# A change to a kernel

A Trainium2 kernel in raw Bass. Each change is traced through the code before it is run; then its result is given, and at the end why.

## The inputs

From the reference program:

~~~python
kernel_name = 'mk_macaron_d1_jaxref_r2_a7ff87'
~~~

The reference program's inputs, by name, type and shape:

~~~text
L0_attn_x: float32 [1, 4096, 1024]
L0_attn_W_in: float32 [2048, 1024]
L0_attn_conv_w: float32 [1024, 4]
L0_attn_conv_b: float32 [1024]
L0_attn_W_xproj: float32 [96, 1024]
L0_attn_W_dt: float32 [1024, 64]
L0_attn_b_dt: float32 [1024]
L0_attn_A_log: float32 [1024, 16]
L0_attn_Dskip: float32 [1024]
L0_attn_W_out: float32 [1024, 1024]
L0_ffn_weight: float32 [1024, 1024]
L0_ffn_bias: float32 [1024]
~~~

## The kernel

This version passes the check below. Parts that the changes do not touch are left out, as marked.

~~~python
from contextlib import ExitStack
import concourse.bass as bass
from concourse import mybir
ALU = mybir.AluOpType
ACT = mybir.ActivationFunctionType
AX_X = mybir.AxisListType.X
F32 = mybir.dt.float32
F16 = mybir.dt.float16
I32 = mybir.dt.int32
RADD = bass.bass_isa.ReduceOp.add
RABSMAX = bass.bass_isa.ReduceOp.absmax
P = 128
L, D = 4096, 1024
NS = 16
R = 64
G = D // P
HALF = 512
T1 = 512
C1 = L // T1
TT1 = T1 // P
# ... lines 21 to 23 left out
XS = 512.0
WS = 8192.0
EXPONENT = 0x7F800000
TINY = 1e-30
EPS = 1e-5
EPS_FFN = 1e-10
ROUND = 1.5 * 2.0 ** 23
def wait(eng, sem, count):
    if isinstance(count, int) and count <= 0:
        return
    eng.wait_ge(sem, count)
def wait_alone(eng, sem, count):
# ... lines 36 to 148 stand in the diff
    ins.then_inc(chain, 1)
    wait(dve, chain, k * 2 + 1)
# ... lines 151 to 155 left out
    nc.vector.tensor_scalar(vn[:, 1:2], mv[:, 0:1], -1.0, None, ALU.mult).then_inc(ready, 1)
def row_scale(pool, nc, vn, minus_half, sn, ready, chain, done, used, k):
    wait(pool, ready, k + 1)
    wait(pool, used, k)
# ... lines 160 to 166 stand in the diff
        wx = sb("wx", [P, G, R + 2 * NS])
        wdt = sb("wdt", [R, D])
        half_bias = sb("half_bias", [P, D])
        conv_w = sb("conv_w", [P, G, 4])
# ... lines 171 to 176 stand in the diff
        xt = sb("xt", [P, 2, G, P], F16)
        xz = [sb(f"xz{i}", [P, 2, 2, G, T2], F16) for i in range(2)]
        up = [sb(f"up{i}", [P, T1 + 3]) for i in range(2)]
        acc = [sb(f"acc{i}", [P, T1]) for i in range(2)]
# ... lines 181 to 196 stand in the diff
        sn = [small[:, 32:34], small[:, 34:36]]
        minus_half = consts["minus_half"]
        def bank(name, shape=(P, HALF)):
            return ctx.enter_context(nc.psum_tensor(name, list(shape), F32))
        p_tr = [bank(f"p_tr{i}") for i in range(2)]
        p_ffn = [bank(f"p_ffn{i}") for i in range(2)]
# ... lines 203 to 208 stand in the diff
        ln_chain = [sem(f"ln{i}_chain") for i in range(2)]
        stats_ready = [sem(f"stats{i}_ready") for i in range(2)]
        pow_done = [sem(f"pow{i}_done") for i in range(2)]
        scale_ready = [sem(f"scale{i}_ready") for i in range(2)]
        xn_done = [sem(f"xn{i}_done") for i in range(2)]
        tr_full = [sem(f"tr_full{i}") for i in range(2)]
        hi_done = [sem(f"hi_done{i}") for i in range(2)]
# ... lines 216 to 222 left out
        ud_done, y0_stored = sem("ud_done"), [sem(f"y0_stored{i}") for i in range(2)]
        b_stored, ct_stored = sem("b_stored"), sem("ct_stored")
        abs_done, exp_done, ln_done = sem("abs_done"), sem("exp_done"), sem("ln_done")
        sp_chain, dt_done, dtu_done = sem("softplus_chain"), sem("dt_done"), sem("dtu_done")
# ... lines 227 to 242 left out
            return v % 2, d * NU + v // 2 + 1
# ... lines 244 to 249 stand in the diff
            for j in range(TT1):
                step(-1, 1, j, True, False, False)
            for j in range(TT1):
# ... lines 253 to 265 left out
        with nc.Block() as block:
            @block.sync
            def _(sp):
                loads = [(wx[:], ins["W_xproj"].rearrange("(g p) m -> p g m", p=P)), (wdt[:], ins["W_dt"]),
                         (half_bias[:], ins["bias"].partition_broadcast(P)),
                         (conv_w[:], ins["conv_w"].rearrange("(g p) k -> p g k", p=P)),
                         (conv_b[:], ins["conv_b"].rearrange("(g p) -> p g", p=P)),
                         (dt_b[:], ins["b_dt"].rearrange("(g p) -> p g", p=P)),
                         (dskip[:], ins["Dskip"].rearrange("(g p) -> p g", p=P))]
                def load_x(k, b, row):
# ... lines 276 to 286 stand in the diff
                            wait_alone(sp, s_free[v % 2], d * NU + v // 2 + 1)
                            sp.dma_start(dram["b"][bass.ds(d * 2, 2)].rearrange("h n t -> n h t"),
                                         xdbl[R:R + NS, :].rearrange("n (h t) -> n h t", h=2)).then_inc(b_stored, 16)
                        if kind == "c":
                            wait_alone(sp, s_free[v % 2], d * NU + v // 2 + 1)
                            with nc.allow_non_contiguous_dma(reason="64 bytes a token"):
                                sp.dma_start(dram["ct"][bass.ds(d * T1, T1), :].rearrange("(t p) n -> p t n", p=P),
                                             ct[:]).then_inc(ct_stored, 16)
# ... lines 295 to 301 stand in the diff
                            for name, tile in (("dt", dt), ("dtu", dtu)):
                                sp.dma_start(dram[name][bass.ds(d * 2, 2), :, g].rearrange("h p t -> p h t"),
                                             tile[g % 2][:].rearrange("p (h t) -> p h t", h=2)
                                             ).then_inc(dt_stored[g % 2], 16)
                def step(i, par, j, f_on, u_on, s_on):
                    f, k = i + 1, (i + 1) * TT1 + j
                    if s_on:
                        s_stores(i - 1, j, 0)
                        s_stores(i - 1, j, 1)
                    if f_on:
                        wait_alone(sp, x1_done, k * 2 + 2)
# ... lines 313 to 318 stand in the diff
                    if f_on and j == TT1 - 1:
# ... lines 320 to 326 left out
                for b in range(2):
                    sp.wait_ge(x1_stored[b], 16 * (L // P) // 2)
# ... lines 329 to 347 stand in the diff
                        wait(pool, x_loaded[j % 2], ((i + 1) * 2 + j // 2 + 1) * 16)
                        wait(pool, x1_stored[j % 2], ((i + 1) * 2 + j // 2) * 16)
                        wait(pool, xn_done[1], k - 1)
                        if isinstance(k, int) and k == 0:
                            pool.wait_ge(const_done, 1)
                        nc.gpsimd.tensor_tensor(x1[j % 2][:], xin[j % 2][:], half_bias[:], ALU.add).then_inc(xb_done, 1)
# ... lines 354 to 359 stand in the diff
                    if f_on:
                        row_scale(pool, nc, vn[1], minus_half, sn[1], stats_ready[1], pow_done[1],
                                  scale_ready[1], xn_done[1], k)
                    if s_on:
                        s_work(i - 1, 1 - par, j, 2)
                        s_work(i - 1, 1 - par, j, 3)
                drive(pool, step, prologue)
            @block.scalar
            def _(act):
                def normalise(n, src, k):
                    wait(act, scale_ready[n], k + 1)
                    wait(act, tr_full[1], k * 2 - 1 + n)
                    nc.scalar.activation(xn[n][:], src, ACT.Identity, bias=sn[n][:, 1:2],
                                         scale=sn[n][:, 0:1]).then_inc(xn_done[n], 1)
                def high(n, k, dst, b):
                    wait(act, tr_full[b], k * 2 + n + 1)
                    nc.scalar.activation(dst, p_tr[b][:].rearrange("p (g t) -> p g t", g=4), ACT.Copy).then_inc(hi_done[b], 1)
                def u_work(i, g):
# ... lines 378 to 380 left out
                    nc.scalar.activation(up[g % 2][:, 3:3 + T1], p_u[g % 2][:], ACT.Copy,
                                         scale=consts["u_scale"]).then_inc(up_done, 1)
                def silu(i, par, g):
                    q = i * G + g
                    wait(act, conv_done, q + 1)
                    if g == 0:
                        wait(act, dtu_done, (i - 1) * G)
                        wait(act, ud_done, (i - 1) * G)
                    nc.scalar.activation(u[par][:, g, :], acc[g % 2][:], ACT.Silu).then_inc(silu_done, 1)
                def s_work(d, j, phase):
                    for v, kind, g in s_units(j, phase, "xd"):
                        if kind == "x":
# ... lines 393 to 396 left out
                            nc.scalar.activation(xdbl[:], p_s[v % 2][0:R + 2 * NS, :], ACT.Copy).then_inc(s_free[v % 2], 1)
                        if kind == "d":
# ... lines 399 to 416 stand in the diff
                    before = (i if j else i - 1, (2 * j - 1) % G)
# ... lines 418 to 423 left out
                    if s_on:
                        s_work(i - 1, j, 0)
# ... lines 426 to 431 stand in the diff
                        s_work(i - 1, j, 2)
                    if f_on:
                        normalise(1, x1[j % 2][:], k)
# ... lines 435 to 450 left out
            def _(dve):
                def low(n, k, src_hi, dst, b):
                    wait(dve, hi_done[b], k * 2 + n + 1)
                    nc.vector.tensor_tensor(dst, p_tr[b][:].rearrange("p (g t) -> p g t", g=4), src_hi,
                                            ALU.subtract).then_inc(tr_split[b], 1)
                def conv(i, g):
# ... lines 457 to 462 left out
                    nc.vector.tensor_scalar(dst[:], src[:, 0:T1], conv_w[:, g, 0:1], conv_b[:, g:g + 1],
                                            ALU.mult, ALU.add).then_inc(conv_chain, 1)
                    for tap in (1, 2):
                        wait(dve, conv_chain, q * 4 + 1 + tap)
                        nc.vector.scalar_tensor_tensor(out=dst[:], in0=src[:, tap:tap + T1], scalar=conv_w[:, g, tap:tap + 1],
                                                       in1=dst[:], op0=ALU.mult, op1=ALU.add).then_inc(conv_chain, 1)
                    nc.vector.tensor_copy(halo[:, g, :], src[:, T1:T1 + 3])
                    wait(dve, conv_chain, q * 4 + 4)
                    nc.vector.scalar_tensor_tensor(out=dst[:], in0=src[:, 3:3 + T1], scalar=conv_w[:, g, 3:4],
                                                   in1=dst[:], op0=ALU.mult, op1=ALU.add).then_inc(conv_done, 1)
                def s_work(d, dpar, j, phase):
                    for v, kind, g in s_units(j, phase, "cy") + s_units_before(j, phase):
                        q = d * G + g
                        if kind == "c":
                            wait(dve, s_full[v % 2], d * NU + v // 2 + 1)
                            wait(dve, ct_stored, d * 16)
                            nc.vector.tensor_copy(ct[:], p_s[v % 2][:, 0:TT1 * P].rearrange(
                                "p (t n) -> p t n", t=TT1)[:, :, R + NS:R + 2 * NS]).then_inc(s_free[v % 2], 1)
                        if kind == "y":
                            wait(dve, s_full[v % 2], d * NU + v // 2 + 1)
                            wait(dve, y0_stored[g // 2 % 2], (d * 2 + g // 4) * 16)
                            nc.vector.tensor_copy(y0[g // 2 % 2][:, :, (g % 2) * P:(g % 2 + 1) * P],
                                                  p_s[v % 2][:].rearrange("p (t n) -> p t n", t=TT1)).then_inc(s_free[v % 2], 1)
                            if g + 2 < G:
                                times_dskip(d, dpar, g + 2)
# ... lines 488 to 514 stand in the diff
                    if f_on:
                        for b in range(2):
                            low(0, k, xt[:, 0, 4 * b:4 * b + 4, :], xt[:, 1, 4 * b:4 * b + 4, :], b)
                    if f_on:
                        if not last(k):
                            wait(dve, x_loaded[(j + 1) % 2], (f * 2 + (j + 1) // 2 + 1) * 16)
                            row_stats(dve, nc, xin[(j + 1) % 2], stats[0], mv[0], vn[0], small[:, 40:41], ln_chain[0],
# ... lines 522 to 527 stand in the diff
                    if f_on:
                        wait(dve, xb_done, k + 1)
                        for h in range(2):
                            wait(dve, ffn_full, k * 2 + h + 1)
                            nc.vector.scalar_tensor_tensor(out=x1[j % 2][:, h * HALF:(h + 1) * HALF], in0=p_ffn[h][:],
                                                           scalar=consts["ffn_scale"],
                                                           in1=x1[j % 2][:, h * HALF:(h + 1) * HALF],
                                                           op0=ALU.mult, op1=ALU.add).then_inc(x1_done, 1)
# ... lines 536 to 540 left out
                    if f_on:
                        for b in range(2):
                            hi, lo = (xz[1 - par][:, a, j // 2, 4 * b:4 * b + 4, (j % 2) * P:(j % 2 + 1) * P] for a in range(2))
# ... lines 544 to 553 left out
            def _(pe):
# ... lines 555 to 562 left out
                def ffn(k):
                    wait(pe, x1_done, k * 2)
# ... lines 565 to 570 stand in the diff
                                                      start=(g == 0 and a == 0), stop=(g == G - 1 and a == 1))
# ... lines 572 to 582 left out
                def s_work(d, dpar, j, phase):
                    for v, kind, g in s_units(j, phase):
# ... lines 585 to 590 stand in the diff
                                                      start=(q == 0), stop=(q == G - 1))
# ... lines 592 to 602 left out
                            mm = nc.tensor.matmul(ps[:], wdt[:, g * P:(g + 1) * P], xdbl[0:R, :], start=True, stop=True)
# ... lines 604 to 610 stand in the diff
                        s_work(i - 1, 1 - par, j, 0)
# ... lines 612 to 619 left out
                    if u_on:
# ... lines 621 to 626 stand in the diff
                    if s_on:
# ... lines 628 to 631 left out
def second_pass(nc, sem, ins, tern, consts, ident, split_dram, dram, out):
    with ExitStack() as ctx:
        def sb(name, shape, dt=F32):
            return ctx.enter_context(nc.sbuf_tensor(name, shape, dt))
# ... lines 636 to 641 left out
        dtu = [sb(f"dtu_{i}", [P, G, T2]) for i in range(2)]
# ... lines 643 to 654 left out
        small = sb("small2", [P, 48])
        stats, mv, vn, sn = small[:, 0:12], small[:, 12:14], small[:, 14:16], small[:, 16:18]
        gs = [small[:, 20 + 8 * t:28 + 8 * t] for t in range(TT2)]
        def banks(name, n, shape=(P, HALF)):
            return [ctx.enter_context(nc.psum_tensor(f"{name}{i}", list(shape), F32)) for i in range(n)]
# ... lines 660 to 662 left out
        const_loaded, w_loaded, a_done, bias_done = (sem(n) for n in ("const_loaded2", "w2_loaded", "a_done", "bias2_done"))
# ... lines 664 to 675 left out
        tok_chain, tok_scale, y_scaled, hi_done = (sem(n) for n in ("tok_chain", "tok_scale", "y_scaled", "hi2_done"))
# ... lines 677 to 692 left out
        def base(i):
# ... lines 694 to 712 left out
        with nc.Block() as block:
            @block.sync
            def _(sp):
# ... lines 716 to 725 left out
                def load_y(c, par):
# ... lines 727 to 729 left out
                    for t in range(TT2):
                        sp.dma_start(y[par][t][:], dram["y0"][bass.ds(c * T2 + t * P, P), :]).then_inc(y_loaded[par], 16)
# ... lines 732 to 800 left out
                    nc.gpsimd.tensor_tensor(carry[:, n, :], h[n % 2][:, :, T2 - 1], consts["one"].to_broadcast([P, G]),
                                            ALU.mult).then_inc(carry_done, 1)
# ... lines 803 to 884 left out
                def normalise(i, c, t):
                    wait(act, scale_ready, c * TT2 + t + 1)
                    if not (isinstance(i, int) and i == 1 and t == 0):
                        b, m = place(i if t else i - 1, "n", 1 - t, 1)
                        wait(act, g_full[b], m + 1)
                    nc.scalar.activation(xn[:], x1[t][:], ACT.Identity, bias=sn[:, 1:2], scale=sn[:, 0:1]).then_inc(xn_done, 1)
# ... lines 891 to 917 left out
            def _(dve):
# ... lines 919 to 946 left out
                def low(i, kind, t):
                    before = {("t", 0): 0, ("t", 1): 2, ("n", 0): 4, ("n", 1): 6}[kind, t]
                    for x in range(2):
                        b, m = place(i, kind, t, x)
                        wait(dve, hi_done, (i - 1) * 8 + before + x + 1)
                        nc.vector.tensor_tensor(tokt[:, 1, 4 * x:4 * x + 4, :], p_g[b][:].rearrange("p (g t) -> p g t", g=4),
                                                tokt[:, 0, 4 * x:4 * x + 4, :], ALU.subtract).then_inc(g_free[b], 1)
# ... lines 954 to 962 left out
                def token_scale(c, cpar, t):
# ... lines 964 to 973 left out
                    nc.vector.reciprocal(gs[t][:, 2:3], gs[t][:, 1:2]).then_inc(tok_chain, 1)
                    nc.vector.tensor_scalar(gs[t][:, 4:5], gs[t][:, 1:2], consts["out_scale"], 1.0 / WS, ALU.mult, ALU.mult)
                    wait(dve, tok_chain, k + 4)
                    nc.vector.tensor_scalar(gs[t][:, 3:4], gs[t][:, 2:3], WS, None, ALU.mult).then_inc(tok_scale, 1)
# ... lines 978 to 1007 left out
            def _(pe):
# ... lines 1009 to 1015 left out
                def unit(i, par, kind, t, x):
# ... lines 1017 to 1046 left out
                    if kind == "z":
                        wait(pe, xz_loaded, i * 32 + 32)
                        if isinstance(i, int) and i == 0:
                            pe.wait_ge(w_loaded, 32)
# ... lines 1051 to 1071 left out
def macaron_block(nc, ins, out):
    dram = {
        "x1": nc.dram_tensor("x1_scratch", [L, D], F32, kind="Internal").ap(),
        "xz": nc.dram_tensor("xz_scratch", [C2, 2, P, G * T2], F16, kind="Internal").ap(),
        "y0": nc.dram_tensor("y0_scratch", [L, D], F32, kind="Internal").ap(),
        "dt": nc.dram_tensor("dt_scratch", [C2, P, G, T2], F32, kind="Internal").ap(),
        "dtu": nc.dram_tensor("dtu_scratch", [C2, P, G, T2], F32, kind="Internal").ap(),
        "b": nc.dram_tensor("b_scratch", [C2, NS, T2], F32, kind="Internal").ap(),
        "ct": nc.dram_tensor("ct_scratch", [L, NS], F32, kind="Internal").ap(),
    }
    split = [nc.dram_tensor(f"{n}_split", [P, 2 * G * D], F16, kind="Internal").ap() for n in ("wz", "wo")]
    with ExitStack() as ctx:
        def sem(name):
            return ctx.enter_context(nc.semaphore(name))
        tern = ctx.enter_context(nc.sbuf_tensor("tern", [P, G, D], F16))
        ident = ctx.enter_context(nc.sbuf_tensor("ident", [P, P], F32))
# ... lines 1088 to 1096 stand in the diff
    import numpy as np
# ... lines 1098 to 1105 left out
    ins = {n: nc.dram_tensor("in_" + n, list(a.shape), mybir.dt.from_np(a.dtype), kind="ExternalInput").ap()
# ... lines 1107 to 1111 left out
~~~

## The check

Each version is built for the chip and then run in the instruction-level simulator with its race detector on. The run must end, and the outputs must be finite and agree with the reference within bounds. A version can fail by a data race, a semaphore race, a deadlock, NaN or inf, wrong values, a read of memory that it has not written, or a refusal by the build. The simulator fills memory that was never written with NaN and refuses most reads of bytes that still belong to an earlier tile.

## Change 1, to the kernel above

~~~diff
--- before.py
+++ after.py
@@ -36,113 +36,6 @@
     if not isinstance(count, int):
         eng.wait_ge(sem, 1)
     wait(eng, sem, count)
-def prepare_weights(nc, sem, w_ffn, w_in, w_out, tern, wu, consts, ident, split_dram):
-    srcs = [w_ffn.rearrange("(k p) m -> p k m", p=P),
-            w_in.rearrange("(k p) m -> p k m", p=P)[:, :, 0:D],
-            w_in.rearrange("(k p) m -> p k m", p=P)[:, :, D:2 * D],
-            w_out.rearrange("(k p) m -> p k m", p=P)]
-    with ExitStack() as ctx:
-        def sb(name, shape, dt):
-            return ctx.enter_context(nc.sbuf_tensor(name, shape, dt))
-        stage = [sb(f"stage{i}", [P, G, D], F32) for i in range(2)]
-        parts = sb("parts", [P, 2, G, D], F16)
-        part = sb("part", [P, 4], F32)
-        total = sb("total", [P, 4], F32)
-        tmp = sb("tmp", [P, 4, 4], F32)
-        w_loaded = [sem(f"w_loaded{i}") for i in range(4)]
-        part_done, total_done, small = sem("w_part_done"), sem("w_total_done"), sem("w_small")
-        factor_done, hi_done, lo_done = sem("w_factor_done"), sem("w_hi_done"), sem("w_lo_done")
-        tern_step, parts_stored, ident_step = sem("tern_step"), sem("w_parts_stored"), sem("ident_step")
-        with nc.Block() as block:
-            @block.sync
-            def _(sp):
-                for m in range(4):
-                    if m == 2:
-                        sp.wait_ge(tern_step, 3)
-                    if m == 3:
-                        sp.wait_ge(hi_done, 1)
-                        sp.wait_ge(lo_done, 1)
-                    sp.dma_start(stage[m % 2][:], srcs[m]).then_inc(w_loaded[m], 16)
-                for m in (2, 3):
-                    sp.wait_ge(hi_done, m)
-                    sp.wait_ge(lo_done, m)
-                    sp.dma_start(split_dram[m - 2], parts[:].rearrange("p a k m -> p (a k m)")).then_inc(parts_stored, 16)
-                sp.wait_ge(parts_stored, 32)
-            @block.gpsimd
-            def _(pool):
-                nc.gpsimd.memset(consts["minus_half"], -0.5)
-                nc.gpsimd.memset(consts["one"], 1.0)
-                nc.gpsimd.memset(ident[:], 0.0).then_inc(ident_step, 1)
-                pool.wait_ge(ident_step, 1)
-                nc.gpsimd.affine_select(out=ident[:], in_=ident[:], compare_op=ALU.not_equal, fill=1.0, base=0,
-                                        pattern=[[-1, P]], channel_multiplier=1).then_inc(ident_step, 1)
-                for m in range(4):
-                    pool.wait_ge(part_done, m + 1)
-                    nc.gpsimd.partition_all_reduce(total[:, m:m + 1], part[:, m:m + 1], P,
-                                                   RADD if m == 0 else RABSMAX).then_inc(total_done, 1)
-            @block.scalar
-            def _(act):
-                for m in range(1, 4):
-                    hi = wu[0] if m == 1 else parts[:, 0]
-                    act.wait_ge(factor_done, m)
-                    if m == 3:
-                        act.wait_ge(parts_stored, 16)
-                    nc.scalar.activation(hi, stage[m % 2][:], ACT.Copy, scale=tmp[:, m, 2:3]).then_inc(hi_done, 1)
-            @block.vector
-            def _(dve):
-                steps = [0]
-                def link(ins):
-                    steps[0] += 1
-                    ins.then_inc(small, 1)
-                    dve.wait_ge(small, steps[0])
-                def reduce(m):
-                    dve.wait_ge(w_loaded[m], 16)
-                    nc.vector.tensor_reduce(part[:, m:m + 1], stage[m % 2][:].rearrange("p k m -> p (k m)"), AX_X,
-                                            ALU.add if m == 0 else ALU.max,
-                                            apply_absolute_value=True).then_inc(part_done, 1)
-                def ternary():
-                    dve.wait_ge(total_done, 1)
-                    link(nc.vector.tensor_scalar(tmp[:, 0, 0:1], total[:, 0:1], 1.0 / (D * D), None, ALU.mult))
-                    link(nc.vector.tensor_scalar(tmp[:, 0, 1:2], tmp[:, 0, 0:1], EPS_FFN, None, ALU.add))
-                    link(nc.vector.reciprocal(tmp[:, 0, 2:3], tmp[:, 0, 1:2]))
-                    link(nc.vector.tensor_scalar(consts["ffn_scale"], tmp[:, 0, 0:1], 0.5 / XS, None, ALU.mult))
-                    w = stage[0][:].rearrange("p k m -> p (k m)")
-                    nc.vector.tensor_scalar(w, w, tmp[:, 0, 2:3], -1.0, ALU.mult, ALU.max).then_inc(tern_step, 1)
-                    dve.wait_ge(tern_step, 1)
-                    nc.vector.tensor_scalar(w, w, 1.0, ROUND, ALU.min, ALU.add).then_inc(tern_step, 1)
-                    dve.wait_ge(tern_step, 2)
-                    nc.vector.tensor_scalar(tern[:].rearrange("p k m -> p (k m)"), w, -ROUND, None,
-                                            ALU.add).then_inc(tern_step, 1)
-                def factor(m):
-                    dve.wait_ge(total_done, m + 1)
-                    link(nc.vector.tensor_scalar(tmp[:, m, 0:1], total[:, m:m + 1], TINY, None, ALU.max))
-                    link(nc.vector.tensor_scalar(tmp[:, m, 1:2].bitcast(I32), tmp[:, m, 0:1].bitcast(I32),
-                                                 EXPONENT, None, ALU.bitwise_and))
-                    link(nc.vector.reciprocal(tmp[:, m, 3:4], tmp[:, m, 1:2]))
-                    nc.vector.tensor_scalar(tmp[:, m, 2:3], tmp[:, m, 3:4], WS, None, ALU.mult).then_inc(factor_done, 1)
-                    dve.wait_ge(factor_done, m)
-                def low(m):
-                    hi, lo = (wu[0], wu[1]) if m == 1 else (parts[:, 0], parts[:, 1])
-                    dve.wait_ge(hi_done, m)
-                    nc.vector.scalar_tensor_tensor(out=lo.rearrange("p k m -> p (k m)"),
-                                                   in0=stage[m % 2][:].rearrange("p k m -> p (k m)"),
-                                                   scalar=tmp[:, m, 2:3], in1=hi.rearrange("p k m -> p (k m)"),
-                                                   op0=ALU.mult, op1=ALU.subtract).then_inc(lo_done, 1)
-                reduce(0)
-                reduce(1)
-                ternary()
-                factor(1)
-                low(1)
-                for m in (2, 3):
-                    reduce(m)
-                    factor(m)
-                    if m == 3:
-                        dve.wait_ge(parts_stored, 16)
-                    low(m)
-                link(nc.vector.tensor_scalar(consts["u_scale"], tmp[:, 1, 1:2], 1.0 / (WS * XS), None, ALU.mult))
-                link(nc.vector.tensor_scalar(consts["half_z"], tmp[:, 2, 1:2], 0.5 / (WS * XS), None, ALU.mult))
-                link(nc.vector.tensor_scalar(consts["out_scale"], tmp[:, 3, 1:2], consts["half_z"], 1.0 / WS,
-                                             ALU.mult, ALU.mult))
 def row_stats(dve, nc, row, stats, mv, vn, idle, chain, ready, read, k):
     for h in range(2):
         ins = nc.vector.bn_stats(stats[:, 6 * h:6 * h + 6], row[:, h * HALF:(h + 1) * HALF])
@@ -160,7 +53,7 @@
     nc.gpsimd.tensor_tensor(sn[:, 0:1], vn[:, 0:1], minus_half, ALU.pow).then_inc(chain, 1)
     wait(pool, chain, k + 1)
     nc.gpsimd.tensor_tensor(sn[:, 1:2], vn[:, 1:2], sn[:, 0:1], ALU.mult).then_inc(done, 1)
-def first_pass(nc, sem, ins, tern, wu, consts, ident, dram):
+def first_pass(nc, sem, ins, tern, wu_all, consts, ident, split_dram, dram):
     with ExitStack() as ctx:
         def sb(name, shape, dt=F32):
             return ctx.enter_context(nc.sbuf_tensor(name, shape, dt))
@@ -171,6 +64,7 @@
         conv_b = sb("conv_b", [P, G])
         dt_b = sb("dt_b", [P, G])
         dskip = sb("dskip", [P, G])
+        wu = [wu_all[:, 0], wu_all[:, 1]]
         xin = [sb(f"xin{i}", [P, D]) for i in range(2)]
         x1 = [sb(f"x1_{i}", [P, D]) for i in range(2)]
         xn = [sb(f"xn{i}", [P, D]) for i in range(2)]
@@ -181,16 +75,25 @@
         halo = sb("halo", [P, G, 3])
         u = [sb(f"u{i}", [P, G, T1]) for i in range(2)]
         ud = [sb(f"ud{i}", [P, T1]) for i in range(2)]
-        y0 = [sb(f"y0_{i}", [P, TT1, 2 * P]) for i in range(2)]
+        late = sb("late", [P, 4 * 2 * T1])
+        y0 = [late[:, i * 2 * T1:(i + 1) * 2 * T1].rearrange("p (t n) -> p t n", t=TT1) for i in range(2)]
+        rel = [late[:, (4 + i) * T1:(5 + i) * T1] for i in range(2)]
+        ex = [late[:, (6 + i) * T1:(7 + i) * T1] for i in range(2)]
+        w_parts = [late[:, i * 4 * T1:(i + 1) * 4 * T1].bitcast(F16).rearrange("p (a k m) -> p a k m", a=2, k=2)
+                   for i in range(2)]
+        late2 = sb("late2", [P, 4 * T1])
+        lg = [late2[:, i * T1:(i + 1) * T1] for i in range(2)]
+        dtu = [late2[:, (2 + i) * T1:(3 + i) * T1] for i in range(2)]
+        w_stage = [u[1][:, 0:4, :].rearrange("p g t -> p (g t)"), u[1][:, 4:8, :].rearrange("p g t -> p (g t)"), late2[:]]
+        ffn_stage = wu_all.rearrange("p a k m -> p (a k m)").bitcast(F32)
         xdbl = sb("xdbl", [R + 2 * NS, T1])
         ct = sb("ct", [P, TT1, NS])
-        rel = [sb(f"rel{i}", [P, T1]) for i in range(2)]
-        ex = [sb(f"ex{i}", [P, T1]) for i in range(2)]
-        lg = [sb(f"lg{i}", [P, T1]) for i in range(2)]
         res = sb("res", [P, T1])
         dt = [sb(f"dt{i}", [P, T1]) for i in range(2)]
-        dtu = [sb(f"dtu{i}", [P, T1]) for i in range(2)]
         small = sb("small1", [P, 64])
+        part = sb("part", [P, 4, 4])
+        whole = sb("whole", [P, 4, 2])
+        tmp = sb("tmp", [P, 4, 4])
         stats = [small[:, 0:12], small[:, 12:24]]
         mv = [small[:, 24:26], small[:, 26:28]]
         vn = [small[:, 28:30], small[:, 30:32]]
@@ -203,6 +106,12 @@
         p_u = [bank(f"p_u{i}") for i in range(2)]
         p_s = [bank(f"p_s{i}") for i in range(2)]
         const_loaded, const_done = sem("const_loaded1"), sem("const_done1")
+        ident_step, ffn_loaded = sem("ident_step"), [sem(f"w_ffn_loaded{i}") for i in range(2)]
+        w_small, part_done, whole_done = sem("w_small"), sem("w_part_done"), sem("w_whole_done")
+        tern_step, tern_done, factor_done = sem("tern_step"), sem("tern_done"), sem("w_factor_done")
+        w_loaded = [sem(f"w_loaded{i}") for i in range(3)]
+        w_hi_done, w_item_done = sem("w_hi_done"), sem("w_item_done")
+        parts_stored = [sem(f"w_parts_stored{i}") for i in range(2)]
         x_loaded = [sem(f"x_loaded{i}") for i in range(2)]
         xb_done, x1_done = sem("xb_done"), sem("x1_done")
         x1_stored = [sem(f"x1_stored{i}") for i in range(2)]
@@ -244,6 +153,12 @@
         def had_u(i, j):
             before = i if j else i - 1
             return not isinstance(i, int) or 0 <= before < C1
+        ITEMS, PER_STEP = 24, 3
+        def w_items(i, j):
+            if not isinstance(i, int) or i > 0:
+                return []
+            first = ((i + 1) * TT1 + j) * PER_STEP
+            return [(t, t // 8, t % 4, t % 8 >= 4) for t in range(first, first + PER_STEP)]
         def drive(eng, step, prologue=None):
             if prologue:
                 prologue()
@@ -276,11 +191,29 @@
                     wait_alone(sp, xn_done[0], k - 1)
                     wait_alone(sp, xb_done, k - 1)
                     sp.dma_start(xin[b][:], ins["x"][bass.ds(row, P), :]).then_inc(x_loaded[b], 16)
+                sources = [ins["W_in"].rearrange("(k p) m -> p k m", p=P)[:, :, 0:D],
+                           ins["W_in"].rearrange("(k p) m -> p k m", p=P)[:, :, D:2 * D],
+                           ins["W_out"].rearrange("(k p) m -> p k m", p=P)]
+                def load_w(t):
+                    if t < ITEMS:
+                        wait(sp, w_item_done, t - 2)
+                        sp.dma_start(w_stage[t % 3].rearrange("p (k m) -> p k m", k=2),
+                                     sources[t // 8][:, 2 * (t % 4):2 * (t % 4) + 2, :]).then_inc(w_loaded[t % 3], 16)
+                def store_w(t, m, q):
+                    wait(sp, w_item_done, t + 1)
+                    sp.dma_start(split_dram[m - 1].rearrange("p (a k m) -> p a k m", a=2, k=G)[:, :, 2 * q:2 * q + 2, :],
+                                 w_parts[t % 2]).then_inc(parts_stored[t % 2], 16)
                 load_x(0, 0, 0)
-                load_x(1, 1, P)
+                for i in range(2):
+                    sp.dma_start(ffn_stage[:, i * 4 * D:(i + 1) * 4 * D].rearrange("p (k m) -> p k m", k=4),
+                                 ins["W_ffn"].rearrange("(k p) m -> p k m", p=P)[:, 4 * i:4 * i + 4, :]
+                                 ).then_inc(ffn_loaded[i], 16)
                 with nc.allow_non_contiguous_dma(reason="small constants"):
                     for dst, src in loads:
                         sp.dma_start(dst, src).then_inc(const_loaded, 16)
+                load_x(1, 1, P)
+                for t in range(PER_STEP):
+                    load_w(t)
                 def s_stores(d, j, phase):
                     for v, kind, g in s_units(j, phase, "xcy") + s_units_before(j, phase):
                         if kind == "x":
@@ -295,7 +228,7 @@
                         if kind == "y" and g % 2:
                             wait_alone(sp, s_free[v % 2], d * NU + v // 2 + 1)
                             sp.dma_start(dram["y0"][bass.ds(d * T1, T1), (g - 1) * P:(g + 1) * P].rearrange(
-                                "(t p) n -> p t n", p=P), y0[g // 2 % 2][:]).then_inc(y0_stored[g // 2 % 2], 16)
+                                "(t p) n -> p t n", p=P), y0[g // 2 % 2]).then_inc(y0_stored[g // 2 % 2], 16)
                         if kind == "d":
                             wait_alone(sp, dt_done, d * G + g + 1)
                             wait_alone(sp, dtu_done, d * G + g + 1)
@@ -313,6 +246,11 @@
                         sp.dma_start(dram["x1"][bass.ds(k * P, P), :], x1[j % 2][:]).then_inc(x1_stored[j % 2], 16)
                         if not last(k + 1):
                             load_x(k + 2, j % 2, k * P + 2 * P)
+                    for t, m, q, split in w_items(i, j):
+                        load_w(t + PER_STEP)
+                    for t, m, q, split in w_items(i, j):
+                        if split and m:
+                            store_w(t, m, q)
                     if s_on:
                         s_stores(i - 1, j, 2)
                         s_stores(i - 1, j, 3)
@@ -329,19 +267,30 @@
                     sp.wait_ge(xz_stored[b], 32 * C1 // 2)
                     sp.wait_ge(y0_stored[b], 16 * C1 * 2)
                     sp.wait_ge(dt_stored[b], 32 * C1 * G // 2)
+                    sp.wait_ge(parts_stored[b], 16 * 4)
                 sp.wait_ge(b_stored, 16 * C1)
                 sp.wait_ge(ct_stored, 16 * C1)
             @block.gpsimd
             def _(pool):
                 def prologue():
+                    nc.gpsimd.memset(consts["one"], 1.0)
+                    nc.gpsimd.memset(minus_half, -0.5).then_inc(ident_step, 1)
+                    nc.gpsimd.memset(ident[:], 0.0).then_inc(ident_step, 1)
+                    pool.wait_ge(ident_step, 2)
+                    nc.gpsimd.affine_select(out=ident[:], in_=ident[:], compare_op=ALU.not_equal, fill=1.0, base=0,
+                                            pattern=[[-1, P]], channel_multiplier=1).then_inc(ident_step, 1)
                     row_scale(pool, nc, vn[0], minus_half, sn[0], stats_ready[0], pow_done[0], scale_ready[0],
                               xn_done[0], 0)
+                    over_partitions(3, RADD)
+                def over_partitions(m, op):
+                    pool.wait_ge(part_done, (m + 1) % 4 + 1)
+                    nc.gpsimd.partition_all_reduce(whole[:, m, 1:2], whole[:, m, 0:1], P, op).then_inc(whole_done, 1)
                 def s_work(d, dpar, j, phase):
                     for v, kind, g in s_units_before(j, phase):
                         q = d * G + g
                         wait(pool, dt_done, q + 1)
                         wait(pool, dt_stored[g % 2], (d * (G // 2) + g // 2) * 32)
-                        nc.gpsimd.tensor_tensor(dtu[g % 2][:], dt[g % 2][:], u[dpar][:, g, :], ALU.mult).then_inc(dtu_done, 1)
+                        nc.gpsimd.tensor_tensor(dtu[g % 2], dt[g % 2][:], u[dpar][:, g, :], ALU.mult).then_inc(dtu_done, 1)
                 def step(i, par, j, f_on, u_on, s_on):
                     k = (i + 1) * TT1 + j
                     if f_on:
@@ -354,6 +303,9 @@
                         if not last(k):
                             row_scale(pool, nc, vn[0], minus_half, sn[0], stats_ready[0], pow_done[0],
                                       scale_ready[0], xn_done[0], k + 1)
+                    for t, m, q, split in w_items(i, j):
+                        if t % 8 == 3:
+                            over_partitions(m, RABSMAX)
                     if s_on:
                         s_work(i - 1, 1 - par, j, 0)
                         s_work(i - 1, 1 - par, j, 1)
@@ -399,18 +351,32 @@
                             q = d * G + g
                             wait(act, s_full[v % 2], d * NU + v // 2 + 1)
                             wait(act, dt_done, q - 1)
-                            nc.scalar.activation(rel[g % 2][:], p_s[v % 2][:], ACT.Relu, bias=dt_b[:, g:g + 1])
-                            nc.scalar.activation(ex[g % 2][:], p_s[v % 2][:], ACT.Abs, bias=dt_b[:, g:g + 1]
+                            nc.scalar.activation(rel[g % 2], p_s[v % 2][:], ACT.Relu, bias=dt_b[:, g:g + 1])
+                            nc.scalar.activation(ex[g % 2], p_s[v % 2][:], ACT.Abs, bias=dt_b[:, g:g + 1]
                                                  ).then_inc(s_free[v % 2], 1)
                             wait(act, s_free[v % 2], d * NU + v // 2 + 1)
-                            nc.scalar.activation(ex[g % 2][:], ex[g % 2][:], ACT.Exp, scale=-1.0).then_inc(exp_done, 1)
+                            nc.scalar.activation(ex[g % 2], ex[g % 2], ACT.Exp, scale=-1.0).then_inc(exp_done, 1)
                             wait(act, exp_done, q + 1)
-                            nc.scalar.activation(lg[g % 2][:], ex[g % 2][:], ACT.Ln, bias=1.0).then_inc(ln_done, 1)
+                            nc.scalar.activation(lg[g % 2], ex[g % 2], ACT.Ln, bias=1.0).then_inc(ln_done, 1)
                 def prologue():
-                    act.wait_ge(x_loaded[0], 16)
+                    normalise(0, xin[0][:], 0)
                     act.wait_ge(const_loaded, 16 * 7)
                     nc.scalar.mul(half_bias[:], half_bias[:], 0.5).then_inc(const_done, 1)
-                    normalise(0, xin[0][:], 0)
+                    for h in range(2):
+                        act.wait_ge(tern_step, 3 + h)
+                        nc.scalar.activation(tern[:, 4 * h:4 * h + 4, :].rearrange("p k m -> p (k m)"),
+                                             ffn_stage[:, h * 4 * D:(h + 1) * 4 * D], ACT.Copy, bias=-ROUND
+                                             ).then_inc(tern_done, 1)
+                def w_high(i, j):
+                    for t, m, q, split in w_items(i, j):
+                        if split:
+                            act.wait_ge(factor_done, m + 1)
+                            act.wait_ge(w_loaded[t % 3], (t // 3 + 1) * 16)
+                            if m:
+                                wait(act, parts_stored[t % 2], 16 * (((m - 1) * 4 + q) // 2))
+                            hi = w_parts[t % 2][:, 0] if m else wu[0][:, 2 * q:2 * q + 2, :]
+                            nc.scalar.activation(hi, w_stage[t % 3].rearrange("p (k m) -> p k m", k=2), ACT.Copy,
+                                                 scale=tmp[:, m, 2:3]).then_inc(w_hi_done, 1)
                 def step(i, par, j, f_on, u_on, s_on):
                     f = i + 1
                     k = f * TT1 + j
@@ -426,6 +392,7 @@
                         s_work(i - 1, j, 1)
                     if f_on and not last(k):
                         normalise(0, xin[(j + 1) % 2][:], k + 1)
+                    w_high(i, j)
                     if had_u(i, j):
                         silu(before[0], par if j else 1 - par, before[1])
                     if s_on and j == 0:
@@ -488,27 +455,85 @@
                         if kind == "d":
                             wait(dve, dt_done, q)
                             wait(dve, exp_done, q + 1)
-                            nc.vector.tensor_scalar(res[:], ex[g % 2][:], 1.0, -1.0, ALU.add, ALU.add).then_inc(sp_chain, 1)
+                            nc.vector.tensor_scalar(res[:], ex[g % 2], 1.0, -1.0, ALU.add, ALU.add).then_inc(sp_chain, 1)
                             wait(dve, sp_chain, q * 3 + 1)
-                            nc.vector.tensor_tensor(res[:], ex[g % 2][:], res[:], ALU.subtract).then_inc(sp_chain, 1)
+                            nc.vector.tensor_tensor(res[:], ex[g % 2], res[:], ALU.subtract).then_inc(sp_chain, 1)
                             wait(dve, ln_done, q + 1)
                             wait(dve, sp_chain, q * 3 + 2)
-                            nc.vector.tensor_tensor(res[:], lg[g % 2][:], res[:], ALU.add).then_inc(sp_chain, 1)
+                            nc.vector.tensor_tensor(res[:], lg[g % 2], res[:], ALU.add).then_inc(sp_chain, 1)
                             wait(dve, sp_chain, q * 3 + 3)
                             wait(dve, dtu_done, q - 1)
                             wait(dve, dt_stored[g % 2], (d * (G // 2) + g // 2) * 32)
-                            nc.vector.tensor_tensor(dt[g % 2][:], res[:], rel[g % 2][:], ALU.add).then_inc(dt_done, 1)
+                            nc.vector.tensor_tensor(dt[g % 2][:], res[:], rel[g % 2], ALU.add).then_inc(dt_done, 1)
                 def times_dskip(d, dpar, g):
                     b, m = unit_at(d, "y", g - 2) if g >= 2 else unit_at(d - 1, "y", g + 6)
                     wait(dve, s_full[b], m)
                     wait(dve, silu_done, d * G + g + 1)
                     nc.vector.tensor_scalar(ud[g % 2][:], u[dpar][:, g, :], dskip[:, g:g + 1], None,
                                             ALU.mult).then_inc(ud_done, 1)
+                steps = [0]
+                def link(ins_):
+                    steps[0] += 1
+                    ins_.then_inc(w_small, 1)
+                    dve.wait_ge(w_small, steps[0])
+                def over_quarters(m, n, op):
+                    link(nc.vector.tensor_reduce(whole[:, m, 0:1], part[:, m, 0:n], AX_X, op))
+                    nc.vector.memset(small[:, 42:43], 0.0).then_inc(part_done, 1)
                 def prologue():
                     nc.vector.memset(halo[:], 0.0)
                     dve.wait_ge(x_loaded[0], 16)
                     row_stats(dve, nc, xin[0], stats[0], mv[0], vn[0], small[:, 40:41], ln_chain[0], stats_ready[0], scale_ready[0], 0)
+                    for h in range(2):
+                        dve.wait_ge(ffn_loaded[h], 16)
+                        ins_ = nc.vector.tensor_reduce(part[:, 3, h:h + 1], ffn_stage[:, h * 4 * D:(h + 1) * 4 * D], AX_X,
+                                                       ALU.add, apply_absolute_value=True)
+                    link(ins_)
+                    over_quarters(3, 2, ALU.add)
+                    dve.wait_ge(whole_done, 1)
+                    link(nc.vector.tensor_scalar(tmp[:, 3, 0:1], whole[:, 3, 1:2], 1.0 / (D * D), None, ALU.mult))
+                    link(nc.vector.tensor_scalar(tmp[:, 3, 1:2], tmp[:, 3, 0:1], EPS_FFN, None, ALU.add))
+                    link(nc.vector.reciprocal(tmp[:, 3, 2:3], tmp[:, 3, 1:2]))
+                    nc.vector.tensor_scalar(consts["ffn_scale"], tmp[:, 3, 0:1], 0.5 / XS, None, ALU.mult)
+                    for h in range(2):
+                        w = ffn_stage[:, h * 4 * D:(h + 1) * 4 * D]
+                        nc.vector.tensor_scalar(w, w, tmp[:, 3, 2:3], -1.0, ALU.mult, ALU.max).then_inc(tern_step, 1)
+                    for h in range(2):
+                        w = ffn_stage[:, h * 4 * D:(h + 1) * 4 * D]
+                        dve.wait_ge(tern_step, 1 + h)
+                        nc.vector.tensor_scalar(w, w, 1.0, ROUND, ALU.min, ALU.add).then_inc(tern_step, 1)
                     dve.wait_ge(const_loaded, 16 * 7)
+                def factor(m):
+                    dve.wait_ge(whole_done, m + 2)
+                    link(nc.vector.tensor_scalar(tmp[:, m, 0:1], whole[:, m, 1:2], TINY, None, ALU.max))
+                    link(nc.vector.tensor_scalar(tmp[:, m, 1:2].bitcast(I32), tmp[:, m, 0:1].bitcast(I32),
+                                                 EXPONENT, None, ALU.bitwise_and))
+                    link(nc.vector.reciprocal(tmp[:, m, 3:4], tmp[:, m, 1:2]))
+                    if m == 0:
+                        link(nc.vector.tensor_scalar(consts["u_scale"], tmp[:, 0, 1:2], 1.0 / (WS * XS), None, ALU.mult))
+                    if m == 1:
+                        link(nc.vector.tensor_scalar(consts["half_z"], tmp[:, 1, 1:2], 0.5 / (WS * XS), None, ALU.mult))
+                    if m == 2:
+                        link(nc.vector.tensor_scalar(consts["out_scale"], tmp[:, 2, 1:2], consts["half_z"], 1.0 / WS,
+                                                     ALU.mult, ALU.mult))
+                    nc.vector.tensor_scalar(tmp[:, m, 2:3], tmp[:, m, 3:4], WS, None, ALU.mult).then_inc(factor_done, 1)
+                    dve.wait_ge(factor_done, m + 1)
+                def w_work(i, j):
+                    for t, m, q, split in w_items(i, j):
+                        if not split:
+                            dve.wait_ge(w_loaded[t % 3], (t // 3 + 1) * 16)
+                            nc.vector.tensor_reduce(part[:, m, q:q + 1], w_stage[t % 3], AX_X, ALU.max,
+                                                    apply_absolute_value=True).then_inc(w_item_done, 1)
+                            if q == 3:
+                                dve.wait_ge(w_item_done, t + 1)
+                                over_quarters(m, 4, ALU.max)
+                        else:
+                            if q == 0:
+                                factor(m)
+                            hi, lo = ((w_parts[t % 2][:, a] if m else wu[a][:, 2 * q:2 * q + 2, :]) for a in range(2))
+                            dve.wait_ge(w_hi_done, m * 4 + q + 1)
+                            nc.vector.scalar_tensor_tensor(out=lo, in0=w_stage[t % 3].rearrange("p (k m) -> p k m", k=2),
+                                                           scalar=tmp[:, m, 2:3], in1=hi,
+                                                           op0=ALU.mult, op1=ALU.subtract).then_inc(w_item_done, 1)
                 def step(i, par, j, f_on, u_on, s_on):
                     f, d = i + 1, i - 1
                     k = f * TT1 + j
@@ -522,6 +547,7 @@
                                       stats_ready[0], scale_ready[0], k + 1)
                     if had_u(i, j):
                         conv(i if j else i - 1, (2 * j - 1) % G)
+                    w_work(i, j)
                     if s_on:
                         s_work(d, 1 - par, j, 0)
                         s_work(d, 1 - par, j, 1)
@@ -565,6 +591,8 @@
                     for h in range(2):
                         for g in range(G):
                             if h == 0 and g % 4 == 0:
+                                if isinstance(k, int) and k == 0:
+                                    pe.wait_ge(tern_done, g // 4 + 1)
                                 wait(pe, tr_split[g // 4], k * 2 + 1)
                             for a in range(2):
                                 mm = nc.tensor.matmul(p_ffn[h][:], xt[:, a, g, :], tern[:, g, h * HALF:(h + 1) * HALF],
@@ -585,6 +613,8 @@
                         wait(pe, s_free[v % 2], d * NU + v // 2)
                         ps = p_s[v % 2]
                         if kind == "x":
+                            if isinstance(d, int) and d == 0:
+                                pe.wait_ge(const_loaded, 16 * 7)
                             wait(pe, silu_done, d * G + G)
                             for q in range(G):
                                 mm = nc.tensor.matmul(ps[0:R + 2 * NS, :], wx[:, q, :], u[dpar][:, q, :],
@@ -604,7 +634,7 @@
                         mm.then_inc(s_full[v % 2], 1)
                 x_bank, x_nth = unit_at(0, "x", 0)
                 def prologue():
-                    pe.wait_ge(const_loaded, 16 * 7)
+                    pe.wait_ge(ident_step, 3)
                 def step(i, par, j, f_on, u_on, s_on):
                     k = (i + 1) * TT1 + j
                     if s_on:
@@ -621,6 +651,8 @@
                         if j == 0:
                             for b in range(2):
                                 wait(pe, tr_split[b], (i * TT1 + TT1) * 2)
+                            if isinstance(i, int) and i == 0:
+                                pe.wait_ge(w_item_done, 8)
                         u_product(i, par, 2 * j)
                     if f_on:
                         turn(1, k)
@@ -1088,9 +1120,7 @@
         c = ctx.enter_context(nc.sbuf_tensor("consts", [P, 8], F32))
         consts = {n: c[:, k:k + 1] for k, n in enumerate(("ffn_scale", "u_scale", "half_z", "out_scale", "minus_half", "one"))}
         with nc.sbuf_tensor("wu", [P, 2, G, D], F16) as wu_t:
-            wu = [wu_t[:, 0], wu_t[:, 1]]
-            prepare_weights(nc, sem, ins["W_ffn"], ins["W_in"], ins["W_out"], tern, wu, consts, ident, split)
-            first_pass(nc, sem, ins, tern, wu, consts, ident, dram)
+            first_pass(nc, sem, ins, tern, wu_t[:], consts, ident, split, dram)
         second_pass(nc, sem, ins, tern, consts, ident, split, dram, out)
 def kernel(L0_attn_x, L0_attn_W_in, L0_attn_conv_w, L0_attn_conv_b, L0_attn_W_xproj, L0_attn_W_dt, L0_attn_b_dt,
            L0_attn_A_log, L0_attn_Dskip, L0_attn_W_out, L0_ffn_weight, L0_ffn_bias):
~~~

### Trace

1. The hunks in order.
- `prepare_weights` is removed, with its block, its `stage`, `parts` and semaphores, and the closing `sp.wait_ge(parts_stored, 32)`.
- The `first_pass` signature takes `wu_all` and `split_dram`; `wu` becomes two views.
- `late` (4096 fp32 a partition) now carries `y0`, `rel`, `ex` and `w_parts`. `late2` carries `lg`, `dtu` and one stage slot; two more stage slots lie in `u[1]`. `ffn_stage` is `wu_all` as F32. `part`, `whole` and `tmp` are new.
- New semaphores: `ident_step`, `ffn_loaded`, `tern_step`, `tern_done`, `w_loaded[3]`, `w_hi_done`, `w_item_done`, `parts_stored[2]` and others.
- `w_items` gives three items a step for i = -1 and 0.
- SP: `load_w`, `store_w`, load order, calls in `step`, final waits.
- Pool: constants, identity, `over_partitions`.
- ACT: ternary conversion in the prologue; `w_high` in `step`.
- DVE: prologue reductions, `factor`, `w_work`.
- PE: waits on `tern_done`, `const_loaded`, `ident_step`, `w_item_done`.
- `macaron_block` calls only `first_pass` inside the `wu` block.

2. Overlays. `w_parts[i]` is 2048 fp32 words, 4096 F16 elements, matching [2, 2, 1024]. Slot 0 covers both `y0` buffers; slot 1 covers `rel` and `ex`. Each `w_stage` view is 2048 fp32 words, matching k=2 by 1024. `ffn_stage` is 2·8·1024 F16, which is 8192 fp32 and holds the whole of W_ffn. The shapes agree.

3. Prologue. Do the ternary conversion and its feeders form a cycle? SP issues the row and both W_ffn halves without waiting on weight work. DVE reduces both halves and `over_quarters(3, 2, ...)` brings `part_done` to 1. Pool's `over_partitions(3, RADD)` waits for `(3 + 1) % 4 + 1` = 1 and raises `whole_done` to 1. Before it, `row_scale` waits on statistics that DVE issued earlier. DVE then raises `tern_step` to 2 with its first two passes and to 3 and 4 with the others; ACT waits for 3 and 4. ACT's leading `normalise` waits on Pool's scale, which is ready earlier. No cycle appears.

4. First items. Step (-1, 0) has t = 0, 1, 2, all reductions. Step (-1, 1) has t = 3, 4, 5. DVE reduces t=3, `part_done` becomes 2, Pool's m=0 wait is `0 + 1 + 1` = 2, and `whole_done` becomes 2, which `factor(0)` expects through `m + 2`. Pool reaches that call after `row_scale` for the next row, whose statistics DVE issues before `w_work`. ACT's `w_high` for t = 4 waits `factor_done` 1. This closes.

Are the loads in time? The prologue loads t = 0..2. At step k SP runs `load_w(t + PER_STEP)` with `wait(sp, w_item_done, t - 2)`, where that inner t is three larger. For item 3 the wait is 1, so slot 0 has been consumed. The slots agree with `t % 3`. For m=0 there is no parts slot, since `hi` goes to `wu`. Items 4 to 7 need no store, so they pass.

5. Does ACT write `wu` while `ffn_stage` is still read? Its own ternary reads come first, and its first `wu` write waits on `factor_done`, which DVE raises after both its rounding passes. ACT's FIFO and the waits put t=4 after the conversion. The PE guard `pe.wait_ge(w_item_done, 8)` covers t = 0..7, exactly the m=0 items.

6. The m=1 items. Step (-1, 2) has t = 6, 7, 8 and step (-1, 3) has 9, 10, 11; item 11 closes the reduction of m=1. Step (0, 0) has `first = ((0 + 1) * 4 + 0) * 3` = 12, so t = 12, 13, 14, all with `split` true, m=1, q = 0, 1, 2. Three items now share two `w_parts` slots within one step. Can the third one get its slot?

ACT's wait is `wait(act, parts_stored[t % 2], 16 * (((m - 1) * 4 + q) // 2))`. For t=12 it is 0, for t=13 it is 0. For t=14 it is `parts_stored[0]` at least 16, the completed store of t=12. No earlier increment exists: `store_w` runs only if `split and m`, so t=12 is the first store.

7. When does SP issue that store? In its step at k = 4 the f_on block comes first: `wait_alone(sp, x1_done, k * 2 + 2)`, that is `x1_done` at least 10. Then a whole loop of `load_w(t + PER_STEP)` runs for t = 12, 13, 14, and only afterwards the loop that calls `store_w`.

Who brings `x1_done` to 10? DVE adds two per token tile, in `for h in range(2)` with `.then_inc(x1_done, 1)`. Counts 9 and 10 belong to k = 4. In DVE's `step` that block stands below `w_work(i, j)`. So DVE must leave `w_work(0, 0)` first.

Inside it, t=14 executes `dve.wait_ge(w_hi_done, m * 4 + q + 1)`, which is 1·4 + 2 + 1 = 7. The `w_hi_done` increments so far are four for t = 4..7 and two for t = 12, 13, giving 6. The seventh is ACT's activation for t=14, held by `parts_stored[0]`.

The cycle is: DVE waits `w_hi_done` 7, ACT waits `parts_stored[0]` 16, SP waits `x1_done` 10, and DVE supplies that only after `w_work`.

8. Could the f_on wait be absent at i = 0? Row tiles 4 to 7 of `x1` are made at i = 0, as `k = (i + 1) * TT1 + j`, so f_on must hold there; the `drive` lines for i = 0 are partly left out. The verdict does not need it: before any store SP also calls `load_w(17)`, whose wait is `w_item_done` at least 15. Fifteen completions include t=14, which DVE finishes only after `w_hi_done` reaches 7. That is a second cycle, independent of `x1_done`.

If i were a register value at that step, `w_items` would return nothing and items 12 to 23 would never run; the final `sp.wait_ge(parts_stored[b], 64)` would then hang too.

9. Does any other instruction raise `parts_stored`? Its only increment is in `store_w`, called at one place. No other queue can free it.

10. Later places. If the run went on, the stores of t = 22 and 23 (step k = 7) read `late` and nothing but SP's end waits for them. ACT's first `rel` and DVE's first `y0` writes at i = 1 show no wait on `parts_stored`. The Trainium skill's DMA page gives the completion semaphore as the ordering available to an author, so this is a possible race. It lies after the stall in step 6.

11. Weighing. The race of step 10 is possible and late. The cycle at k = 4 is fixed by counts alone and holds on every schedule: three split items, two slots, and the freeing store queued behind waits that need the third item. The forecast is a hang with DVE, ACT and SP stuck at t = 14.

Verdict before the run: it deadlocks (chance of passing: 3 in 100).

### Result

The version deadlocked.

~~~text
DeadlockException: Deadlock detected!
simulate(): machine quiescent with 7 timeline(s) still parked — deadlock:
  Core 0: DVE waits for ACT, ACT waits for SP, SP waits for DVE.
  The program has branches, so an instruction said to be still to come may never run.
  Core 0: DVE is stuck at I-3119 (TensorScalarPtr, kernel.py:534): w_hi_done (Sem114) is 6 and must be >= 7. ACT I-1699 (Activation, kernel.py:378) would add 1, but ACT is stuck at it; 5 more instructions would add to it.
  Core 0: ACT is stuck at I-1699 (Activation, kernel.py:378): w_parts_stored0 (Sem116) is 0 and must be >= 16. SP I-126 (DMACopy, kernel.py:204) would add 16, but comes 6 instructions after I-115, where SP is stuck; 3 more instructions would add to it.
  Core 0: SP is stuck at I-115 (DMACopy, kernel.py:246): x1_done (Sem121) is 8 and must be >= 10. DVE I-3122 (TensorScalarPtr, kernel.py:558) would add 1, but comes 2 instructions after I-3119, where DVE is stuck; 39 more instructions would add to it.
  Core 0: PE is stuck at I-6096 (EventSemaphore, just before kernel.py:587): xn1_done (Sem133) is 4 and must be >= 5. ACT I-1702 (Activation, kernel.py:324) would add 1, but comes 2 instructions after I-1699, where ACT is stuck; 19 more instructions would add to it.
  Core 0: PL is stuck at I-1056 (EventSemaphore, just before kernel.py:53): stats1_ready (Sem127) is 4 and must be >= 5. DVE I-3134 (TensorScalarPtr, kernel.py:49) would add 1, but comes 10 instructions after I-3119, where DVE is stuck; 19 more instructions would add to it.
~~~

## Trying a fix

Steps 6 and 7: DVE at `w_hi_done` 6 of 7, ACT at `w_parts_stored0` 0 of 16, SP at `x1_done` 8 of 10. SP must store each item before the next load and before `x1_done`. Step 10's unguarded `late` reuse is mended too.

~~~diff
--- before.py
+++ after.py
@@ -242,4 +242,8 @@
                         s_stores(i - 1, j, 0)
                         s_stores(i - 1, j, 1)
+                    for t, m, q, split in w_items(i, j):
+                        if split and m:
+                            store_w(t, m, q)
+                        load_w(t + PER_STEP)
                     if f_on:
                         wait_alone(sp, x1_done, k * 2 + 2)
@@ -247,9 +251,4 @@
                         if not last(k + 1):
                             load_x(k + 2, j % 2, k * P + 2 * P)
-                    for t, m, q, split in w_items(i, j):
-                        load_w(t + PER_STEP)
-                    for t, m, q, split in w_items(i, j):
-                        if split and m:
-                            store_w(t, m, q)
                     if s_on:
                         s_stores(i - 1, j, 2)
@@ -352,4 +351,6 @@
                             wait(act, s_full[v % 2], d * NU + v // 2 + 1)
                             wait(act, dt_done, q - 1)
+                            if g == 0:
+                                act.wait_ge(parts_stored[1], 16 * 4)
                             nc.scalar.activation(rel[g % 2], p_s[v % 2][:], ACT.Relu, bias=dt_b[:, g:g + 1])
                             nc.scalar.activation(ex[g % 2], p_s[v % 2][:], ACT.Abs, bias=dt_b[:, g:g + 1]
@@ -449,4 +450,6 @@
                             wait(dve, s_full[v % 2], d * NU + v // 2 + 1)
                             wait(dve, y0_stored[g // 2 % 2], (d * 2 + g // 4) * 16)
+                            if g == 0:
+                                dve.wait_ge(parts_stored[0], 16 * 4)
                             nc.vector.tensor_copy(y0[g // 2 % 2][:, :, (g % 2) * P:(g % 2 + 1) * P],
                                                   p_s[v % 2][:].rearrange("p (t n) -> p t n", t=TT1)).then_inc(s_free[v % 2], 1)
~~~

The store of t=12 now needs only `w_item_done` 13, so ACT gets its slot for t=14, and likewise t=23 after t=21. Each moved wait ends earlier in DVE's order than `x1_done`, so no new cycle appears. Four stores per slot give the 64 that guards `rel`, `ex` and `y0`. The remaining risk is an overlay hazard in left-out lines that the stall hid. Chance of passing: 82 in 100.

The patched version passed the check.

The run confirms that the cycle is cured, not that a chip, on which the patched version was not run, behaves alike. All the weight work stays. "SP must store each item before the next load" asks too much: the store of t = 12 need only precede `load_w(17)` and the `x1_done` wait, since `load_w(15)` and `load_w(16)` wait for items 12 and 13. The `g == 0` guards, not tested alone, guess from the left-out `s_units` that g = 0 comes first.

## Why change 1 failed

An in-order queue cannot reach an increment that stands behind a wait depending on it; this follows from the code and the message. Before the change, `prepare_weights` ran in its own block, where SP's stores waited on `hi_done` and `lo_done` alone, with no token work in the queue. A chip would hang too, since the waits are real; the Trainium skill's page on debugging hangs names unsatisfiable semaphore waits as a cause.

The trace in hindsight. The trace's forecast was right, and steps 6 and 7 decided it.

The result settles step 8's doubt: SP did stand at the `x1_done` wait, so f_on held at k = 4. The second cycle there, `load_w(17)` needing 15, was never reached but follows from the code.

Step 10's possible race was not shown by a run, because the stall came first. ACT's last waits on `parts_stored` are 48 a slot, while four stores make 64. The patched version waits for 64 before the `g == 0` writes of `rel`, `ex` and `y0`. Its pass does not show whether those waits were needed: within one ring a later packet's write comes after an earlier packet's read, so a later load that was waited for could also have ordered the store's reads, and parts of ACT's `step` are left out.

To carry over. When work that reuses buffers is interleaved into a per-step loop, check that in its own queue the store that frees a buffer stands ahead of any wait that needs the item reusing it.
